# A change to a kernel

A Trainium2 kernel in Tile for eight cores. Each change is traced through the code before it is run; then its result is given, and at the end why.

## The inputs

From the reference program:

~~~python
kernel_name = 'mk_macaron_d1_jaxref_r4_090946'
~~~

The reference program's inputs, by name, type and shape, before any split over the cores:

~~~text
L0_attn_x: bfloat16 [16, 512, 256]
L0_attn_Wq: bfloat16 [256, 256]
L0_attn_bq: bfloat16 [256]
L0_attn_Wk: bfloat16 [256, 256]
L0_attn_bk: bfloat16 [256]
L0_attn_Wv: bfloat16 [256, 256]
L0_attn_bv: bfloat16 [256]
L0_attn_Wf: bfloat16 [256, 256]
L0_attn_bf: bfloat16 [256]
L0_ffn_router_w: bfloat16 [256, 16]
L0_ffn_wg_r: bfloat16 [16, 256, 64]
L0_ffn_wu_r: bfloat16 [16, 256, 64]
L0_ffn_wd_r: bfloat16 [16, 64, 256]
L0_ffn_wg_s: bfloat16 [2, 256, 128]
L0_ffn_wu_s: bfloat16 [2, 256, 128]
L0_ffn_wd_s: bfloat16 [2, 128, 256]
~~~

## The kernel

This version passes the check below.

~~~python
import numpy as np
import concourse.bass as bass
import concourse.tile as tile
from concourse import mybir
from concourse.libnrt import ArmIdentity
from concourse.kernels.custom_comms.operand import get_peer_info
F32 = mybir.dt.float32
F16 = mybir.dt.float16
BF16 = mybir.dt.bfloat16
ALU = mybir.AluOpType
ACTF = mybir.ActivationFunctionType
AX = mybir.AxisListType
ENG = mybir.EngineType
NB = 2
NT = 4
D = 256
NE = 16
H = 16
HD = 16
EPS = 1e-5
def input_shard_spec():
    return {"L0_attn_x": (("core_a", "core_b", "hbm"), None, None)}
def _tables():
    base = 24.0 ** (1.0 / 8)
    slopes = (1.0 / base ** np.arange(1, 9, dtype=np.float32)).astype(np.float32)
    c = np.zeros((128, 2, 4, 512), np.float32)
    pos = np.arange(512, dtype=np.float32)
    tile_of = pos // 128
    upper = (pos % 128) >= 64
    for g in range(4):
        for h4 in range(4):
            h = g * 4 + h4
            fwd = h < 8
            s = 4.0 * float(slopes[h % 8]) * (1.0 if fwd else -1.0)
            hi = float(np.float16(s))
            lo = float(np.float16(s - hi))
            r = 32 * h4 + 16
            c[r, 0, g] = hi
            c[r + 1, 0, g] = lo
            c[r + 2, 0, g] = pos
            c[r + 3, 0, g] = pos
            c[r, 1, g] = pos
            c[r + 1, 1, g] = pos
            c[r + 2, 1, g] = -hi
            c[r + 3, 1, g] = -lo
            for kt in range(4):
                here = tile_of == kt
                qm = here & (~upper if fwd else upper)
                km = here & (upper if fwd else ~upper)
                c[r + 4 + kt, 0, g] = np.where(qm, -1600.0, 0.0)
                c[r + 4 + kt, 1, g] = np.where(km, 1.0, 0.0)
    return c.reshape(128, 4096).astype(np.float16)
def kernel(tc, ins, outs):
    nc = tc.nc
    x_in = ins["L0_attn_x"]
    out = outs[0]
    V, S, G, T = nc.vector, nc.scalar, nc.gpsimd, nc.tensor
    from contextlib import ExitStack
    with ExitStack() as es:
        ep = es.enter_context
        cp = ep(tc.sbuf_pool(name="const", bufs=1))
        wk = ep(tc.sbuf_pool(name="work", bufs=2))
        big = ep(tc.psum_pool(name="big", bufs=3))
        msc = ep(tc.psum_pool(name="msc", bufs=2))
        dr = ep(tc.tile_pool(name="dram", bufs=2, space=bass.MemoryType.DRAM))
        x_bf = cp.tile([128, NB, NT, D], BF16, name="x_bf")
        nc.sync.dma_start(out=x_bf[:, 0], in_=x_in[0].rearrange("(t p) d -> p t d", p=128))
        const = nc.inline_tensor(_tables(), name="attn_tables")
        idc = nc.inline_tensor(np.eye(128, dtype=np.float16), name="ident_tab")
        identh = cp.tile([128, 128], F16, name="identh")
        nc.scalar.dma_start(out=identh[:], in_=idc[:])
        wr = cp.tile([128, 2, NE], BF16, name="wr")
        nc.scalar.dma_start(out=wr[:], in_=ins["L0_ffn_router_w"].rearrange("(k p) e -> p k e", p=128))
        wgs = cp.tile([128, 2, 2, 128], BF16, name="wgs")
        wus = cp.tile([128, 2, 2, 128], BF16, name="wus")
        for n in range(2):
            nc.sync.dma_start(out=wgs[:, :, n], in_=ins["L0_ffn_wg_s"][n].rearrange("(k p) m -> p k m", p=128))
            nc.sync.dma_start(out=wus[:, :, n], in_=ins["L0_ffn_wu_s"][n].rearrange("(k p) m -> p k m", p=128))
        wg = cp.tile([128, 2, NE, 64], BF16, name="wg")
        wu = cp.tile([128, 2, NE, 64], BF16, name="wu")
        for q in range(2):
            e0, e1 = 8 * q, 8 * q + 8
            for k in range(2):
                nc.sync.dma_start(out=wg[:, k, e0:e1], in_=ins["L0_ffn_wg_r"][e0:e1, k * 128:(k + 1) * 128].rearrange("e p m -> p e m"))
                nc.sync.dma_start(out=wu[:, k, e0:e1], in_=ins["L0_ffn_wu_r"][e0:e1, k * 128:(k + 1) * 128].rearrange("e p m -> p e m"))
            if q == 0:
                nc.sync.dma_start(out=x_bf[:, 1], in_=x_in[1].rearrange("(t p) d -> p t d", p=128))
        wds = cp.tile([128, 2, D], BF16, name="wds")
        nc.sync.dma_start(out=wds[:], in_=ins["L0_ffn_wd_s"].rearrange("n m d -> m n d"))
        wd = cp.tile([128, 8, D], BF16, name="wd")
        nc.sync.dma_start(out=wd[:], in_=ins["L0_ffn_wd_r"].rearrange("(j w) m d -> (w m) j d", w=2))
        wraw = cp.tile([128, 4, 2, D], BF16, name="wraw")
        for i, n in enumerate("qkvf"):
            nc.sync.dma_start(out=wraw[:, i], in_=ins["L0_attn_W" + n].rearrange("(k p) d -> p k d", p=128))
        bqk = cp.tile([128, 2, 4], BF16, name="bqk")
        G.memset(bqk[:], 0.0)
        for i, n in enumerate("qk"):
            src = ins["L0_attn_b" + n].rearrange("(g h d) -> h d g", g=4, h=4)
            for h4 in range(4):
                nc.sync.dma_start(out=bqk[32 * h4:32 * h4 + 16, i], in_=src[h4])
        bv = cp.tile([128, 2, 1], BF16, name="bv")
        nc.sync.dma_start(out=bv[:], in_=ins["L0_attn_bv"].rearrange("(k p o) -> p k o", p=128, o=1))
        bfr = cp.tile([1, D], BF16, name="bfr")
        nc.sync.dma_start(out=bfr[:], in_=ins["L0_attn_bf"].rearrange("(o d) -> o d", o=1))
        ctab = cp.tile([128, 2, 4, 512], F16, name="ctab")
        nc.sync.dma_start(out=ctab[:].rearrange("p i g n -> p (i g n)"), in_=const[:])
        nhalf = cp.tile([128, NT], F32, name="nhalf")
        G.memset(nhalf[:], -0.5)
        onesb = cp.tile([1, 128], BF16, name="onesb")
        G.memset(onesb[:], 1.0)
        wqk = cp.tile([128, 2, 2, 4, 4, 32], BF16, name="wqk")
        G.memset(wqk[:], 0.0)
        for i in range(2):
            for k in range(2):
                G.tensor_copy(
                    wqk[:, i, k, :, :, 0:16],
                    wraw[:, i, k].rearrange("p (g h d) -> p g h d", g=4, h=4),
                )
        bq32 = cp.tile([128, 2, 4], F32, name="bq32")
        G.tensor_copy(bq32[:], bqk[:])
        btot = cp.tile([128, D], F32, name="btot")
        bvb = cp.tile([128, 2, 128], BF16, name="bvb")
        G.tensor_copy(bvb[:], bv[:].to_broadcast([128, 2, 128]))
        pb = msc.tile([128, 512], F32, name="pb", tag="m")
        for k in range(2):
            T.matmul(pb[:, :D], bvb[:, k], wraw[:, 3, k], start=(k == 0), stop=False)
        T.matmul(pb[:, :D], onesb[:], bfr[:], start=False, stop=True)
        V.tensor_copy(btot[:], pb[:, :D])
        xr = [cp.tile([128, NT, D], F32, name=f"xr{b}") for b in range(NB)]
        vv = [cp.tile([128, NT, H, HD + 1], F16, name=f"vv{b}") for b in range(NB)]
        for b in range(NB):
            G.memset(vv[b][:, :, :, HD:HD + 1], 1.0)
        yb = [cp.tile([128, NT, D], BF16, name=f"yb{b}") for b in range(NB)]
        recv = [cp.tile([128, 7, NT, D], BF16, name=f"recv{b}") for b in range(NB)]
        def ln(src, lo):
            st = wk.tile([128, NT, 6], F32, name="st")
            mv = wk.tile([128, NT, 2], F32, name="mv")
            for t in range(NT):
                V.bn_stats(st[:, t], src[:, t])
                V.bn_aggr(mv[:, t], st[:, t])
            ve = wk.tile([128, NT], F32, name="ve")
            V.tensor_scalar_add(ve[:], mv[:, :, 1], EPS)
            rs = wk.tile([128, NT], F32, name="rs")
            G.tensor_tensor(rs[:], ve[:], nhalf[:], op=ALU.pow)
            res = []
            hi = wk.tile([128, NT, D], F16, name="xh")
            if lo:
                xn = wk.tile([128, NT, D], F32, name="xn", bufs=1)
                lt = wk.tile([128, NT, D], F16, name="xl", bufs=1)
            for t in range(NT):
                V.tensor_scalar(hi[:, t], src[:, t], mv[:, t, 0:1], rs[:, t:t + 1], op0=ALU.subtract, op1=ALU.mult)
            parts = [hi]
            if lo:
                for t in range(NT):
                    V.tensor_scalar(xn[:, t], src[:, t], mv[:, t, 0:1], rs[:, t:t + 1], op0=ALU.subtract, op1=ALU.mult)
                G.tensor_sub(lt[:], xn[:], hi[:])
                parts.append(lt)
            for j, p in enumerate(parts):
                ps = msc.tile([128, 2, NT, 128], F16, name="pst", tag="m")
                for k in range(2):
                    for t in range(NT):
                        T.transpose(ps[:, k, t], p[:, t, k * 128:(k + 1) * 128], identh[:])
                xt = wk.tile([128, 2, NT * 128], F16, name=f"xt{j}")
                S.copy(xt[:].rearrange("p k n -> p (k n)"), ps[:].rearrange("p k t n -> p (k t n)"))
                res.append(xt)
            return res
        def router(xh, xl):
            pl = msc.tile([128, NT, NE], F32, name="pl", tag="m")
            for t in range(NT):
                n = 0
                for part in (xh, xl):
                    for k in range(2):
                        T.matmul(pl[:, t], part[:, k, t * 128:(t + 1) * 128], wr[:, k], start=(n == 0), stop=(n == 3))
                        n += 1
            lg = wk.tile([128, NT, NE], F32, name="lg")
            V.tensor_copy(lg[:], pl[:])
            top = wk.tile([128, NT, 8], F32, name="top")
            for t in range(NT):
                V.max(top[:, t], lg[:, t])
            e = wk.tile([128, NT, NE], F32, name="e")
            V.tensor_tensor(e[:], lg[:], top[:, :, 0:1].to_broadcast([128, NT, NE]), op=ALU.subtract)
            S.activation(e[:], e[:], ACTF.Tanh, scale=0.5)
            em = wk.tile([128, NT, NE], F32, name="em")
            V.tensor_scalar(em[:], e[:], -1.0, 1.0, op0=ALU.mult, op1=ALU.add)
            V.reciprocal(em[:], em[:])
            V.scalar_tensor_tensor(e[:], e[:], 1.0, em[:], op0=ALU.add, op1=ALU.mult)
            mk = wk.tile([128, NT, NE], F32, name="mk")
            V.tensor_tensor(mk[:], lg[:], top[:, :, 1:2].to_broadcast([128, NT, NE]), op=ALU.is_ge)
            V.tensor_tensor(mk[:], mk[:], e[:], op=ALU.mult)
            ss = wk.tile([128, NT], F32, name="ss")
            dn = wk.tile([128, NT], F32, name="dn")
            V.reduce_sum(ss[:], e[:], axis=AX.X)
            V.reduce_sum(dn[:], mk[:], axis=AX.X)
            V.scalar_tensor_tensor(dn[:], ss[:], 1e-9, dn[:], op0=ALU.mult, op1=ALU.add)
            V.reciprocal(dn[:], dn[:])
            cm = wk.tile([128, NT, NE], F16, name="cm")
            V.tensor_tensor(cm[:], mk[:], dn[:].unsqueeze(2).to_broadcast([128, NT, NE]), op=ALU.mult)
            pc = msc.tile([16, NT * 128], F16, name="pc", tag="m")
            for t in range(NT):
                T.transpose(pc[:, t * 128:(t + 1) * 128], cm[:, t], identh[:])
            ct = wk.tile([16, NT * 128], F16, name="ct")
            V.tensor_copy(ct[:], pc[:])
            cd = dr.tile([NE, NT * 128], F16, name="cd")
            nc.sync.dma_start(out=cd[:], in_=ct[:])
            cb = wk.tile([128, 8, NT * 128], F16, name="cb")
            cv = cd[:].rearrange("(j w) n -> w j n", w=2)
            for w in range(2):
                nc.sync.dma_start(out=cb[64 * w:64 * w + 64], in_=cv[w].partition_broadcast(64))
            return cb
        def ffn(b, src, dst, silu):
            xh, xl = ln(src, True)
            cb = router(xh, xl)
            hh = wk.tile([128, 10, 512], F16, name="hh")
            for j in range(10):
                pg = big.tile([128, 2, 512], F32, name="pg", tag="b")
                for u in range(2):
                    for k in range(2):
                        if j < 2:
                            w = (wgs, wus)[u][:, k, j]
                        else:
                            w = (wg, wu)[u][:, k, 2 * (j - 2):2 * (j - 2) + 2].rearrange("p e m -> p (e m)")
                        T.matmul(pg[:, u], w, xh[:, k], start=(k == 0), stop=(k == 1))
                th = wk.tile([128, 512], F32, name="th")
                if silu:
                    S.activation(th[:], pg[:, 0], ACTF.Silu)
                else:
                    S.activation(th[:], pg[:, 0], ACTF.Tanh, scale=0.5)
                    V.scalar_tensor_tensor(th[:], th[:], 1.0, pg[:, 0], op0=ALU.add, op1=ALU.mult)
                if j < 2:
                    V.tensor_tensor(hh[:, j], th[:], pg[:, 1], op=ALU.mult)
                else:
                    hp = wk.tile([128, 512], F32, name="hp", bufs=7)
                    V.tensor_tensor(hp[:], th[:], pg[:, 1], op=ALU.mult)
                    G.tensor_tensor(hh[:, j], hp[:], cb[:, j - 2], op=ALU.mult)
            for t in range(NT):
                pd = msc.tile([128, 512], F32, name="pd", tag="m")
                for j in range(10):
                    w = wds[:, j] if j < 2 else wd[:, j - 2]
                    T.matmul(pd[:, :D], hh[:, j, t * 128:(t + 1) * 128], w, start=(j == 0), stop=(j == 9))
                V.scalar_tensor_tensor(dst[:, t], pd[:, :D], 0.5 if silu else 0.25, src[:, t], op0=ALU.mult, op1=ALU.add)
        def attn(b):
            (xh,) = ln(xr[b], False)
            G.tensor_tensor(xr[b][:], xr[b][:], btot[:].unsqueeze(1).to_broadcast([128, NT, D]), op=ALU.add)
            qk = [wk.tile([128, 4, 512], F16, name=f"qk{i}") for i in range(2)]
            def proj(g):
                for i in range(2):
                    pq = msc.tile([128, 512], F32, name="pq", tag="m")
                    for k in range(2):
                        T.matmul(pq[:], wqk[:, i, k, g].rearrange("p h d -> p (h d)"), xh[:, k], start=(k == 0), stop=(k == 1))
                    V.scalar_tensor_tensor(qk[i][:, g], pq[:], bq32[:, i, g:g + 1], ctab[:, i, g], op0=ALU.add, op1=ALU.add)
            def vproj():
                for t in range(NT):
                    pv = msc.tile([128, 512], F32, name="pv", tag="m")
                    for k in range(2):
                        T.matmul(pv[:, :D], xh[:, k, t * 128:(t + 1) * 128], wraw[:, 2, k], start=(k == 0), stop=(k == 1))
                    S.copy(vv[b][:, t, :, 0:HD], pv[:, :D].rearrange("p (h d) -> p h d", h=H))
            ao = wk.tile([128, NT, D], F16, name="ao")
            def scores(g):
                fwd = g < 2
                pts = []
                for kt in range(NT):
                    n0 = kt * 128 if fwd else 0
                    n = 512 - kt * 128 if fwd else (kt + 1) * 128
                    pt = wk.tile([128, 4, n], BF16, name=f"pt{kt if fwd else 3 - kt}", bufs=2)
                    for hp in range(2):
                        sc = big.tile([128, 2, 512], F32, name="sc", tag="b")
                        for h2 in range(2):
                            r = 32 * (hp * 2 + h2)
                            T.matmul(
                                sc[:, h2, :n],
                                qk[1][r:r + 32, g, kt * 128:(kt + 1) * 128],
                                qk[0][r:r + 32, g, n0:n0 + n],
                                start=True, stop=True,
                            )
                        S.activation(pt[:, 2 * hp:2 * hp + 2], sc[:, :, :n], ACTF.Exp, scale=0.25)
                    dg = 0 if fwd else n - 128
                    G.affine_select(
                        out=pt[:, :, dg:dg + 128], in_=pt[:, :, dg:dg + 128],
                        compare_op=ALU.is_ge, fill=0.0, base=0,
                        pattern=[[0, 4], [1 if fwd else -1, 128]],
                        channel_multiplier=-1 if fwd else 1,
                    )
                    pts.append((pt, n0))
                return pts
            def pv_(g, pts):
                fwd = g < 2
                pa = msc.tile([128, NT, 4, HD + 1], F32, name="pa", tag="m")
                for t in range(NT):
                    kts = list(range(t + 1)) if fwd else list(range(t, NT))
                    for h4 in range(4):
                        for i, kt in enumerate(kts):
                            pt, n0 = pts[kt]
                            T.matmul(
                                pa[:, t, h4], pt[:, h4, t * 128 - n0:t * 128 - n0 + 128], vv[b][:, kt, g * 4 + h4],
                                start=(i == 0), stop=(i == len(kts) - 1),
                            )
                rz = wk.tile([128, NT, 4], F32, name="rz")
                V.reciprocal(rz[:], pa[:, :, :, HD])
                V.tensor_tensor(
                    ao[:, :, g * 64:(g + 1) * 64].rearrange("p t (h d) -> p t h d", h=4),
                    pa[:, :, :, 0:HD], rz[:].unsqueeze(3).to_broadcast([128, NT, 4, HD]), op=ALU.mult,
                )
            proj(0)
            prev = None
            for g in range(4):
                cur = scores(g)
                if g < 3:
                    proj(g + 1)
                if g == 0:
                    vproj()
                if prev is not None:
                    pv_(g - 1, prev)
                prev = cur
            pv_(3, prev)
            pt_ = msc.tile([128, 2, NT, 128], F16, name="pat", tag="m")
            for k in range(2):
                for t in range(NT):
                    T.transpose(pt_[:, k, t], ao[:, t, k * 128:(k + 1) * 128], identh[:])
            at = wk.tile([128, 2, 512], F16, name="at")
            S.copy(at[:].rearrange("p k n -> p (k n)"), pt_[:].rearrange("p k t n -> p (k t n)"))
            for t in range(NT):
                po = msc.tile([128, 512], F32, name="po", tag="m")
                for k in range(2):
                    T.matmul(po[:, :D], at[:, k, t * 128:(t + 1) * 128], wraw[:, 3, k], start=(k == 0), stop=(k == 1))
                V.tensor_tensor(xr[b][:, t], po[:, :D], xr[b][:, t], op=ALU.add)
        ffn(0, x_bf[:, 0], xr[0], True)
        attn(0)
        ffn(1, x_bf[:, 1], xr[1], False)
        attn(1)
        where = {}
        for k in range(256):
            a = ArmIdentity(k, n=256)
            where[(k // 128, a.logical)] = a
        with tc.collective(replica_groups=[list(range(8))], shared_outs=[r[:] for r in recv], sems=NB) as cc:
            for b in range(NB):
                ffn(b, xr[b], yb[b], b == 1)
                nc.sync.dma_start(out=out[b].rearrange("(t p) d -> p t d", p=128), in_=yb[b][:])
                for arm in tc.SwitchCoreId([ENG.Pool, ENG.SP], n=256):
                    r = arm.logical % 8
                    if r:
                        dst = where[(int(arm) // 128, arm.logical - r)]
                        p = get_peer_info(arm.pa, dst.pa)
                        cc.remote_dma(
                            recv[b][:, r - 1], yb[b][:], remote_sem=cc.sems[b],
                            pid=p.peer_pid, routing_id=p.peer_routing_id, dma_engine_mask=p.peer_dma_mask,
                        )
                    else:
                        if b == 0:
                            cc.wait_entry_barrier(synchronizes=[recv[0][:]])
                        inc = 0
                        for q in range(1, 8):
                            src = where[(int(arm) // 128, arm.logical + q)]
                            inc += get_peer_info(src.pa, arm.pa).peer_dma_mask.bit_count()
                        cc.wait_inc(cc.sems[b], inc, acquire=[recv[b][:]])
                        for q in range(1, 8):
                            nc.sync.dma_start(
                                out=out[2 * q + b].rearrange("(t p) d -> p t d", p=128), in_=recv[b][:, q - 1],
                            )
~~~

## The check

Each version is built for the chip and then run in the instruction-level simulator with its race detector on. The run must end, and the outputs must be finite and agree with the reference within bounds. A version can fail by a data race, a semaphore race, a deadlock, NaN or inf, wrong values, a read of memory that it has not written, or a refusal by the build. The simulator fills memory that was never written with NaN and refuses most reads of bytes that still belong to an earlier tile. Tile gives a tile its slot at its first write; tiles of one tag take their slots in the order in which the code first writes them, while other ready work may be reordered; a deadlock over slots is found when the kernel is built.

## Change 1, to the kernel above

~~~diff
--- before.py
+++ after.py
@@ -60,8 +60,8 @@
         ep = es.enter_context
         cp = ep(tc.sbuf_pool(name="const", bufs=1))
         wk = ep(tc.sbuf_pool(name="work", bufs=2))
-        big = ep(tc.psum_pool(name="big", bufs=3))
-        msc = ep(tc.psum_pool(name="msc", bufs=2))
+        big = ep(tc.psum_pool(name="big", bufs=1))
+        msc = big
         dr = ep(tc.tile_pool(name="dram", bufs=2, space=bass.MemoryType.DRAM))
         x_bf = cp.tile([128, NB, NT, D], BF16, name="x_bf")
         nc.sync.dma_start(out=x_bf[:, 0], in_=x_in[0].rearrange("(t p) d -> p t d", p=128))
@@ -121,7 +121,7 @@
         btot = cp.tile([128, D], F32, name="btot")
         bvb = cp.tile([128, 2, 128], BF16, name="bvb")
         G.tensor_copy(bvb[:], bv[:].to_broadcast([128, 2, 128]))
-        pb = msc.tile([128, 512], F32, name="pb", tag="m")
+        pb = msc.tile([128, 512], F32, name="pb", tag="ma")
         for k in range(2):
             T.matmul(pb[:, :D], bvb[:, k], wraw[:, 3, k], start=(k == 0), stop=False)
         T.matmul(pb[:, :D], onesb[:], bfr[:], start=False, stop=True)
@@ -132,18 +132,19 @@
             G.memset(vv[b][:, :, :, HD:HD + 1], 1.0)
         yb = [cp.tile([128, NT, D], BF16, name=f"yb{b}") for b in range(NB)]
         recv = [cp.tile([128, 7, NT, D], BF16, name=f"recv{b}") for b in range(NB)]
-        def ln(src, lo):
-            st = wk.tile([128, NT, 6], F32, name="st")
-            mv = wk.tile([128, NT, 2], F32, name="mv")
+        def ln(src, lo, s):
+            tg = "m" + s
+            st = wk.tile([128, NT, 6], F32, name="st" + s)
+            mv = wk.tile([128, NT, 2], F32, name="mv" + s)
             for t in range(NT):
                 V.bn_stats(st[:, t], src[:, t])
                 V.bn_aggr(mv[:, t], st[:, t])
-            ve = wk.tile([128, NT], F32, name="ve")
+            ve = wk.tile([128, NT], F32, name="ve" + s)
             V.tensor_scalar_add(ve[:], mv[:, :, 1], EPS)
-            rs = wk.tile([128, NT], F32, name="rs")
+            rs = wk.tile([128, NT], F32, name="rs" + s)
             G.tensor_tensor(rs[:], ve[:], nhalf[:], op=ALU.pow)
             res = []
-            hi = wk.tile([128, NT, D], F16, name="xh")
+            hi = wk.tile([128, NT, D], F16, name="xh" + s)
             if lo:
                 xn = wk.tile([128, NT, D], F32, name="xn", bufs=1)
                 lt = wk.tile([128, NT, D], F16, name="xl", bufs=1)
@@ -156,16 +157,16 @@
                 G.tensor_sub(lt[:], xn[:], hi[:])
                 parts.append(lt)
             for j, p in enumerate(parts):
-                ps = msc.tile([128, 2, NT, 128], F16, name="pst", tag="m")
+                ps = msc.tile([128, 2, NT, 128], F16, name="pst", tag=tg)
                 for k in range(2):
                     for t in range(NT):
                         T.transpose(ps[:, k, t], p[:, t, k * 128:(k + 1) * 128], identh[:])
-                xt = wk.tile([128, 2, NT * 128], F16, name=f"xt{j}")
+                xt = wk.tile([128, 2, NT * 128], F16, name=f"xt{j}{s}")
                 S.copy(xt[:].rearrange("p k n -> p (k n)"), ps[:].rearrange("p k t n -> p (k t n)"))
                 res.append(xt)
             return res
         def router(xh, xl):
-            pl = msc.tile([128, NT, NE], F32, name="pl", tag="m")
+            pl = msc.tile([128, NT, NE], F32, name="pl", tag="mf")
             for t in range(NT):
                 n = 0
                 for part in (xh, xl):
@@ -195,7 +196,7 @@
             V.reciprocal(dn[:], dn[:])
             cm = wk.tile([128, NT, NE], F16, name="cm")
             V.tensor_tensor(cm[:], mk[:], dn[:].unsqueeze(2).to_broadcast([128, NT, NE]), op=ALU.mult)
-            pc = msc.tile([16, NT * 128], F16, name="pc", tag="m")
+            pc = msc.tile([16, NT * 128], F16, name="pc", tag="mf")
             for t in range(NT):
                 T.transpose(pc[:, t * 128:(t + 1) * 128], cm[:, t], identh[:])
             ct = wk.tile([16, NT * 128], F16, name="ct")
@@ -207,12 +208,12 @@
             for w in range(2):
                 nc.sync.dma_start(out=cb[64 * w:64 * w + 64], in_=cv[w].partition_broadcast(64))
             return cb
-        def ffn(b, src, dst, silu):
-            xh, xl = ln(src, True)
+        def ffn(b, src, dst, silu, wide):
+            xh, xl = ln(src, True, "f")
             cb = router(xh, xl)
             hh = wk.tile([128, 10, 512], F16, name="hh")
             for j in range(10):
-                pg = big.tile([128, 2, 512], F32, name="pg", tag="b")
+                pg = big.tile([128, 2, 512], F32, name="pg", tag="s" if wide and j % 3 else "g", bufs=2 if wide and j % 3 else 1)
                 for u in range(2):
                     for k in range(2):
                         if j < 2:
@@ -233,24 +234,24 @@
                     V.tensor_tensor(hp[:], th[:], pg[:, 1], op=ALU.mult)
                     G.tensor_tensor(hh[:, j], hp[:], cb[:, j - 2], op=ALU.mult)
             for t in range(NT):
-                pd = msc.tile([128, 512], F32, name="pd", tag="m")
+                pd = msc.tile([128, 512], F32, name="pd", tag="mf")
                 for j in range(10):
                     w = wds[:, j] if j < 2 else wd[:, j - 2]
                     T.matmul(pd[:, :D], hh[:, j, t * 128:(t + 1) * 128], w, start=(j == 0), stop=(j == 9))
                 V.scalar_tensor_tensor(dst[:, t], pd[:, :D], 0.5 if silu else 0.25, src[:, t], op0=ALU.mult, op1=ALU.add)
         def attn(b):
-            (xh,) = ln(xr[b], False)
+            (xh,) = ln(xr[b], False, "a")
             G.tensor_tensor(xr[b][:], xr[b][:], btot[:].unsqueeze(1).to_broadcast([128, NT, D]), op=ALU.add)
             qk = [wk.tile([128, 4, 512], F16, name=f"qk{i}") for i in range(2)]
             def proj(g):
                 for i in range(2):
-                    pq = msc.tile([128, 512], F32, name="pq", tag="m")
+                    pq = msc.tile([128, 512], F32, name="pq", tag="ma")
                     for k in range(2):
                         T.matmul(pq[:], wqk[:, i, k, g].rearrange("p h d -> p (h d)"), xh[:, k], start=(k == 0), stop=(k == 1))
                     V.scalar_tensor_tensor(qk[i][:, g], pq[:], bq32[:, i, g:g + 1], ctab[:, i, g], op0=ALU.add, op1=ALU.add)
             def vproj():
                 for t in range(NT):
-                    pv = msc.tile([128, 512], F32, name="pv", tag="m")
+                    pv = msc.tile([128, 512], F32, name="pv", tag="ma")
                     for k in range(2):
                         T.matmul(pv[:, :D], xh[:, k, t * 128:(t + 1) * 128], wraw[:, 2, k], start=(k == 0), stop=(k == 1))
                     S.copy(vv[b][:, t, :, 0:HD], pv[:, :D].rearrange("p (h d) -> p h d", h=H))
@@ -263,7 +264,7 @@
                     n = 512 - kt * 128 if fwd else (kt + 1) * 128
                     pt = wk.tile([128, 4, n], BF16, name=f"pt{kt if fwd else 3 - kt}", bufs=2)
                     for hp in range(2):
-                        sc = big.tile([128, 2, 512], F32, name="sc", tag="b")
+                        sc = big.tile([128, 2, 512], F32, name="sc", tag="s", bufs=2)
                         for h2 in range(2):
                             r = 32 * (hp * 2 + h2)
                             T.matmul(
@@ -284,7 +285,7 @@
                 return pts
             def pv_(g, pts):
                 fwd = g < 2
-                pa = msc.tile([128, NT, 4, HD + 1], F32, name="pa", tag="m")
+                pa = msc.tile([128, NT, 4, HD + 1], F32, name="pa", tag="ma")
                 for t in range(NT):
                     kts = list(range(t + 1)) if fwd else list(range(t, NT))
                     for h4 in range(4):
@@ -312,20 +313,20 @@
                     pv_(g - 1, prev)
                 prev = cur
             pv_(3, prev)
-            pt_ = msc.tile([128, 2, NT, 128], F16, name="pat", tag="m")
+            pt_ = msc.tile([128, 2, NT, 128], F16, name="pat", tag="ma")
             for k in range(2):
                 for t in range(NT):
                     T.transpose(pt_[:, k, t], ao[:, t, k * 128:(k + 1) * 128], identh[:])
             at = wk.tile([128, 2, 512], F16, name="at")
             S.copy(at[:].rearrange("p k n -> p (k n)"), pt_[:].rearrange("p k t n -> p (k t n)"))
             for t in range(NT):
-                po = msc.tile([128, 512], F32, name="po", tag="m")
+                po = msc.tile([128, 512], F32, name="po", tag="ma")
                 for k in range(2):
                     T.matmul(po[:, :D], at[:, k, t * 128:(t + 1) * 128], wraw[:, 3, k], start=(k == 0), stop=(k == 1))
                 V.tensor_tensor(xr[b][:, t], po[:, :D], xr[b][:, t], op=ALU.add)
-        ffn(0, x_bf[:, 0], xr[0], True)
+        ffn(0, x_bf[:, 0], xr[0], True, True)
         attn(0)
-        ffn(1, x_bf[:, 1], xr[1], False)
+        ffn(1, x_bf[:, 1], xr[1], False, False)
         attn(1)
         where = {}
         for k in range(256):
@@ -333,7 +334,7 @@
             where[(k // 128, a.logical)] = a
         with tc.collective(replica_groups=[list(range(8))], shared_outs=[r[:] for r in recv], sems=NB) as cc:
             for b in range(NB):
-                ffn(b, xr[b], yb[b], b == 1)
+                ffn(b, xr[b], yb[b], b == 1, b == 1)
                 nc.sync.dma_start(out=out[b].rearrange("(t p) d -> p t d", p=128), in_=yb[b][:])
                 for arm in tc.SwitchCoreId([ENG.Pool, ENG.SP], n=256):
                     r = arm.logical % 8
~~~

### Trace

1. Hunks in order.
- Pools: `big` becomes `bufs=1` and `msc = big`, so there is one PSUM pool and slot counts go by tag.
- `pb` moves to tag `"ma"`.
- `ln` gains `s`. `st`, `mv`, `ve`, `rs`, `xh` and `xt{j}` get a suffix in `work`, and `pst` takes `"mf"` or `"ma"`.
- `pl`, `pc` and `pd` take `"mf"`.
- `ffn` gains `wide`. `pg` takes `"s"` (2 bufs) or `"g"` (1 buf).
- `pq`, `pv`, `pa`, `pat` and `po` take `"ma"`. `sc` takes `"s"`, `bufs=2`.
- The calls pass `wide`: True, False, then `b == 1`.

2. PSUM space. `pg` and `sc` are [2, 512] F32 = 4096 bytes, two banks each. `"g"` 1 × 2 = 2 banks and `"s"` 2 × 2 = 4. `"ma"` holds at most 2048 bytes (`pq`; `pst` is 2·4·128·2 = 2048; `pa` is 4·4·17·4 = 1088), so 1 bank. `"mf"` likewise is 1 bank. The sum is 2 + 4 + 1 + 1 = 8, the whole PSUM of eight banks per partition that the Trainium skill gives. It fits with none spare.

3. Does `pg` straddle anything by its tag? For `wide`, j = 0, 3, 6, 9 give `"g"`, and j = 1, 2, 4, 5, 7, 8 give `"s"` with `bufs=2`. Non-wide always gives `"g"` with `bufs=1`. The `bufs` of each tag agrees at every use, `sc` included. Each matmul writes `pg[:, u]`, 512 fp32, exactly one bank.

4. Can the single slots lock up? Take `"mf"` in one `ffn`: `pst` for `hi`, `pst` for `lt`, `pl`, `pc`, then `pd` four times. `pst` hi is released by `S.copy(xt...)`, which needs only the transposes. `pst` lo follows; `pl` needs both `xt` tiles, already copied out. `pl` ends at `V.tensor_copy(lg[:], pl[:])`, `pc` at `V.tensor_copy(ct[:], pc[:])`, and each `pd` at its `scalar_tensor_tensor`. No tile needs a later `"mf"` tile before it is released.

5. `"ma"`: `pb` ends at `V.tensor_copy(btot[:], pb[:, :D])`. In `attn`: `pst`, two `pq`, then per g two `pq`, four `pv` at g = 0, one `pa` from g = 1. Trip g = 0: `scores(0)` needs `proj(0)`, and its `sc` tiles end at the Exp into `pt`. Trip g = 2: `scores(2)` writes the third `pt` generation with `bufs=2`; it needs generation 0 released by `pv_(0, prev)`, which stands in trip 1. Last: `pv_(3, prev)`, then `pat`, then `po`. Every wait points backwards in code order, so no cycle.

6. `"s"` and `"g"` across calls: `ffn(0)` wide uses `"s"` before `attn(0)`; `ffn(1)` uses `"g"` only, so it can run beside `attn(0)`. In the final loop b = 0 uses `"g"`, and b = 1 uses both after `attn(1)`. Each `pg` ends at `V.tensor_tensor(..., pg[:, 1], ...)`. With one `"g"` slot, j waits for j − 1's multiply, which needs `th` only; for j ≥ 2 `hp` has 7 slots freed by the G multiply with `cb`, and `cb` comes from `router`, earlier in code. No cycle.

7. New names: do readers see the right tiles? `ln` returns `res` objects and its callers use them; `tg = "m" + s` gives `"mf"` and `"ma"`. Every call supplies the new arguments. No operand or engine changes.

8. SBUF: do the separate names cost room? The list `xr` has two simultaneously live tiles in a `bufs=1` pool, told apart only by `name`, so slots go by name where no tag is given. So `xhf` and `xha` are two tags, and `xt0f`, `xt1f`, `xt0a` three. Growth: `xh` 4·256·2 = 2048 × 2 bufs = 4096; `xt` one more, 2048 × 2 = 4096; `st`, `mv`, `ve`, `rs` (96 + 32 + 16 + 16) × 2 = 320. Total 8512 bytes per partition, which is not small, so the sum is due.

9. `const`, bytes: `x_bf` 4096, `identh` 256, `wr` 64, `wgs` + `wus` 2048, `wg` + `wu` 8192, `wds` 1024, `wd` 4096, `wraw` 4096: 23872. `bqk` 16, `bv` 4, `bfr` 512, `ctab` 8192, `nhalf` 16, `onesb` 256, `wqk` 4096, `bq32` 32, `btot` 1024, `bvb` 512: 14660. `xr` 8192, `vv` 4·16·17·2·2 = 4352, `yb` 4096, `recv` 7·4·256·2·2 = 28672: 45312. Sum 83844.

10. `work` before the change: `st` to `rs` 320, `xh` 4096, `xn` 4096, `xl` 2048, `xt0` + `xt1` 8192: 18752. `lg`, `e`, `em`, `mk` 2048, `top` 256, `ss` + `dn` 64, `cm` 256, `ct` 2048: 4672. `cb` 16384, `hh` 20480, `th` 4096, `hp` 2048·7 = 14336: 55296. `qk0` + `qk1` 16384, `ao` 4096, `pt0`..`pt3` (4096 + 3072 + 2048 + 1024)·2 = 20480, `rz` 128, `at` 4096: 45184. Sum 123904.

11. Before: 83844 + 123904 = 207748 bytes. The Trainium skill's SBUF page gives 224 KiB active less 16 KiB of DMA-descriptor scratch, about 208 KiB = 212992. The passing kernel leaves 5244. After: 207748 + 8512 = 216260, over by 3268 bytes before any padding, which only adds. Does anything give room back? No hunk removes or shrinks an SBUF tile: `xn` and `xl` keep `bufs=1`, `hp` keeps 7, and both pools stay open to the end of the `ExitStack`. The overflow stands if the scratch is reserved in full; the printed lines do not set its size.

12. Remaining places: semaphores, `wait_inc`, `remote_dma` and the entry barrier are untouched. Values are unchanged, since only placement differs.

13. Weighing: PSUM fits exactly, the slot orders close, and data flow is the same. The one fault is SBUF, 216260 bytes against about 212992, met when the builder places the pools and so ahead of any run. The forecast is a refusal for lack of space; the doubt left is the exact size of the reserve.

Verdict before the run: the build refuses it (chance of passing: 24 in 100).

### Result

The version was refused by the build.

~~~text
ValueError: Not enough space for pool "work" with 129.5 kb per partition, max_allocated=0 in MemoryType.SB. There was 125.90625 kb per partition left
Pool allocated at kernel.py:72
~~~

## Trying a fix

Steps 8 to 11 found it. The message's 129.5 kb is `work` (step 10's 123904 plus 8512, padded); its 125.90625 kb is what `const` leaves. The gap is 3680 bytes. One buffer each for `xhf` and `xha` returns 4096 and keeps the streams separate.

~~~diff
--- before.py
+++ after.py
@@ -145,5 +145,5 @@
             G.tensor_tensor(rs[:], ve[:], nhalf[:], op=ALU.pow)
             res = []
-            hi = wk.tile([128, NT, D], F16, name="xh" + s)
+            hi = wk.tile([128, NT, D], F16, name="xh" + s, bufs=1)
             if lo:
                 xn = wk.tile([128, NT, D], F32, name="xn", bufs=1)
~~~

`work` falls from 132608 to 128512 bytes against 128928 available, leaving 416. Each `ln` call makes one `hi`; its readers, `G.tensor_sub` and the transposes, need no later `hi`, so one slot per name only makes the next call wait for earlier ones. PSUM needs exactly eight banks, and the other tags' waits point backwards. The remaining risk is a fault in the new PSUM tags that the refusal hid. Chance of passing: 88 in 100.

The patched version passed the check.

The run confirms that `work` now fits and that no second fault stood behind the refusal; the patched version was not run on a chip. It is a cure: the tiles really need 4096 bytes less. It gives up the second buffer within `xhf` and within `xha`, so a later `hi` of the same suffix waits, while the two streams stay separate. One buffer each for `ao` and `at` would also free 4096 bytes, untried.

## Why change 1 failed

The deciding rule, in the message, is that `work` must fit in what SBUF has left. Without `tag=`, a tile takes its name as its tag, and each tag gets its own `bufs` slots, so each suffix in `ln` that splits a shared name adds slots. In the passing kernel `ffn` and `attn` shared those names, which kept 4896 bytes free once small tiles are rounded up to 32 bytes.

On a chip. The build refuses this version, so no program exists and nothing reaches a chip.

The trace in hindsight. Steps 8 to 11 decided it: per-name slots, the growth and the sum against the limit. Padding was left out of those figures. Step 11's "leaves 5244" is really 4896; "over by 3268" is really 3680, a shortfall the step hedged as before padding. Rounding explains 188 of the 348 bytes between 5244 and 4896 (60 in `const`, 128 in `work`), and 64 more in the growth; the other 160 are space missing from the assumed 212992. Step 8's 8512 is 8576 when rounded.

Step 6's "j waits for j − 1's multiply" holds only when `wide` is False; when wide, `"g"` serves j = 0, 3, 6, 9, so j = 3 waits for j = 0. Step 5's "per g two `pq`" is false for g = 3, since `proj(g + 1)` runs only for g < 3; the slot order is not harmed.

The doubt about the reserve is settled by the space the build reported: with `const` at 83904 bytes rounded, the two pools have 212832 bytes, 160 fewer than 208 KiB. The printed lines do not show what takes those 160. The patched version, with the same PSUM tags, passed, which also settles the eight-bank fit and the slot order.

To carry over. When tiles without a tag get new name suffixes in a nearly full SBUF pool, recount the pool as the bytes of each distinct name, rounded up to a multiple of 32, times its `bufs`, and compare the sum with what the other pools leave.
